# A change to a kernel

A Trainium2 kernel in Tile for eight cores. Each change is traced through the code before it is run; then its result is given, and at the end why.

## The inputs

From the reference program:

~~~python
kernel_name = 'mk_adaln_d1_jaxref_r8_d9799a'
~~~

The reference program's inputs, by name, type and shape, before any split over the cores:

~~~text
L0_attn_x: bfloat16 [8, 512, 128]
L0_attn_Wq: bfloat16 [128, 1024]
L0_attn_Wk: bfloat16 [128, 1024]
L0_attn_Wv: bfloat16 [128, 1024]
L0_attn_Wo: bfloat16 [1024, 128]
L0_attn_rel_emb: bfloat16 [32, 16]
L0_ffn_gate_w: bfloat16 [2, 128]
L0_ffn_w1: bfloat16 [2, 128, 512]
L0_ffn_b1: bfloat16 [2, 512]
L0_ffn_w2: bfloat16 [2, 512, 128]
L0_ffn_b2: bfloat16 [2, 128]
L0_ffn_sw1: bfloat16 [128, 512]
L0_ffn_sb1: bfloat16 [512]
L0_ffn_sw2: bfloat16 [512, 128]
L0_ffn_sb2: bfloat16 [128]
L0_c: bfloat16 [8, 128]
L0_wmod: bfloat16 [128, 768]
~~~

## The kernel

This version passes the check below.

~~~python
import numpy as np
import ml_dtypes
from concourse import mybir
import concourse.bass as bass
from concourse.kernels.custom_comms.mesh import tile_mesh_allgather_device
BF = mybir.dt.bfloat16
HF = mybir.dt.float16
F32 = mybir.dt.float32
AF = mybir.ActivationFunctionType
ALU = mybir.AluOpType
AX = mybir.AxisListType
BUCKET_STARTS = [0, 1, 2, 3, 4, 5, 6, 7, 8, 12, 16, 23, 32, 46, 64, 91]
ALPHA = 3.5
POOL_STEPS = (0, 1, 3, 5, 9, 11, 13)
DVE_STEPS = (2, 4, 6, 8, 10, 12, 14)
def input_shard_spec():
    b = ("core_a", "core_b", "hbm")
    return {"L0_attn_x": (b, None, None), "L0_c": (b, None)}
def _bucket(d):
    n = -d
    base = 16 if n < 0 else 0
    n = abs(n)
    return base + sum(1 for s in BUCKET_STARTS[1:] if n >= s)
def kernel(tc, ins, outs):
    nc = tc.nc
    x_d, c_d = ins["L0_attn_x"], ins["L0_c"]
    out_d = outs[0]
    groups = [list(range(8))]
    E = mybir.EngineType
    oh = np.zeros((32, 512 + 128), np.float32)
    for i in range(511):
        oh[_bucket(255 - i), i] += 1.0
        oh[15, i] -= 1.0
    oh[31, 512:] += 1.0
    oh[15, 512:] -= 1.0
    oh_d = nc.inline_tensor(oh.astype(ml_dtypes.bfloat16), name="oh_tab")
    eye = np.eye(128, dtype=np.float32)
    rev = np.kron(np.eye(2), np.eye(64)[::-1])
    idh_d = nc.inline_tensor(np.concatenate([eye, rev], 1).astype(np.float16), name="idh_tab")
    idb_d = nc.inline_tensor(eye.astype(ml_dtypes.bfloat16), name="idb_tab")
    with tc.sbuf_pool(name="const", bufs=1) as cp, tc.sbuf_pool(name="work", bufs=2) as wp, \
            tc.psum_pool(name="ps", bufs=1) as ps, tc.manual_schedule(engines={E.PE, E.Activation, E.DVE, E.Pool, E.SP}):
        def mm(out, lhsT, rhs, start, stop, **kw):
            return nc.tensor.matmul(out, lhsT, rhs, start=start, stop=stop, **kw)
        def misc(shape, dtype=F32):
            return ps.tile(shape, dtype, name="m", tag="m", bufs=4)
        def big(shape=(128, 1024), dtype=F32):
            return ps.tile(list(shape), dtype, name="S", tag="S", bufs=2)
        x = cp.tile([128, 2, 2, 128], BF, name="x")
        ccol = cp.tile([128, 1], BF, name="ccol")
        idhr = cp.tile([128, 256], HF, name="idhr")
        idh = idhr[:, 0:128]
        wmod = cp.tile([128, 6, 128], BF, name="wmod")
        wk = cp.tile([128, 1024], BF, name="wk")
        wq = cp.tile([128, 1024], BF, name="wq")
        wv = cp.tile([128, 1024], BF, name="wv")
        idb = cp.tile([128, 128], BF, name="idb")
        rel = cp.tile([32, 16], BF, name="rel")
        oht = cp.tile([32, 640], BF, name="oht")
        rows = cp.tile([14, 128], BF, name="rows")
        nc.sync.dma_start(out=x[:], in_=x_d[0].rearrange("(h p b) d -> p h b d", p=128, b=2))
        nc.sync.dma_start(out=ccol[:], in_=c_d.rearrange("o d -> d o"))
        nc.sync.dma_start(out=idhr[:], in_=idh_d[:, :])
        nc.sync.dma_start(out=rel[:], in_=ins["L0_attn_rel_emb"][:, :])
        nc.sync.dma_start(out=oht[:], in_=oh_d[:, :])
        nc.sync.dma_start(out=wmod[:], in_=ins["L0_wmod"].rearrange("k (s d) -> k s d", s=6))
        nc.sync.dma_start(out=wk[:], in_=ins["L0_attn_Wk"][:, :])
        nc.sync.dma_start(out=wq[:], in_=ins["L0_attn_Wq"][:, :])
        nc.sync.dma_start(out=wv[:], in_=ins["L0_attn_Wv"][:, :])
        nc.sync.dma_start(out=idb[:], in_=idb_d[:, :])
        b1z = cp.tile([128, 1536], BF, name="b1z")
        nc.gpsimd.memset(b1z[:], 0.0)
        nc.gpsimd.dma_start(out=b1z[0:1, 0:1024], in_=ins["L0_ffn_b1"].rearrange("(o e) h -> o (e h)", o=1))
        nc.gpsimd.dma_start(out=b1z[0:1, 1024:1536], in_=ins["L0_ffn_sb1"].rearrange("(o h) -> o h", o=1))
        wsrc = cp.tile([128, 512], BF, name="wsrc")
        nc.vector.memset(wsrc[:], 0.0)
        epsc = cp.tile([128, 1], F32, name="epsc")
        nc.vector.memset(epsc[:], 1e-5)
        nc.scalar.preload_act_table_set("natural_log_exp_and_others")
        ones = cp.tile([128, 128], BF, name="ones")
        nc.gpsimd.memset(ones[:], 1.0)
        ones2 = cp.tile([128, 256], BF, name="ones2")
        nc.gpsimd.memset(ones2[:], 1.0)
        v = cp.tile([128, 4, 16, 65], HF, name="v")
        nc.gpsimd.memset(v[:, :, :, 64:65], 1.0)
        tiny = cp.tile([128, 1], F32, name="tiny")
        nc.gpsimd.memset(tiny[:], 1e-30)
        nc.gpsimd.dma_start(out=rows[0:8, :], in_=ins["L0_ffn_b1"].rearrange("e (c p) -> (e c) p", p=128))
        nc.gpsimd.dma_start(out=rows[8:12, :], in_=ins["L0_ffn_sb1"].rearrange("(c p) -> c p", p=128))
        nc.gpsimd.dma_start(out=rows[12:14, :], in_=ins["L0_ffn_gate_w"][:, :])
        wps_ = [big()]
        def warm(n, w=512):
            for _ in range(n):
                mm(wps_[0][:, 0:w], wsrc[:, 0:128], wsrc[:, 0:w], True, True)
        def ln_stats(blocks, tag):
            n = len(blocks)
            st = wp.tile([128, n, 6], F32, name="st" + tag)
            mv = wp.tile([128, n, 2], F32, name="mv" + tag)
            for i, b in enumerate(blocks):
                nc.vector.bn_stats(st[:, i, :], b)
            for i, b in enumerate(blocks):
                nc.vector.bn_aggr(mv[:, i, :], st[:, i, :])
            return mv
        def ln_rstd(mv, n, tag):
            lv = wp.tile([128, n, 1], F32, name="lv" + tag)
            nc.scalar.activation(lv[:], mv[:, :, 1:2], AF.Ln, bias=epsc[:])
            rs = wp.tile([128, n, 1], F32, name="rs" + tag)
            nc.scalar.activation(rs[:], lv[:], AF.Exp, scale=-0.5)
            return rs
        en = cp.tile([128, 1], F32, name="en")
        sg = cp.tile([128, 1], F32, name="sg")
        shl = cp.tile([128, 2], BF, name="shl")
        xn = cp.tile([128, 4, 128], HF, name="xn")
        modc = cp.tile([128, 4], F32, name="modc")
        ca1, cb1, sa, sb = (modc[:, j:j + 1] for j in range(4))
        hT = cp.tile([128, 512], HF, name="hT")
        def xnorm(eng, h, b, mv, rs):
            eng.tensor_scalar(xn[:, 2 * h + b, :], x[:, h, b, :], mv[:, b, 0:1], rs[:, b, :], ALU.subtract, ALU.mult)
        hTr = cp.tile([128, 512], HF, name="hTr")
        hp_ = {}
        def hperm(h, rev):
            t = hp_[h, rev] = misc([128, 2, 128])
            for b in range(2):
                mm(t[:, b ^ rev, :], xn[:, 2 * h + b, :], idhr[:, rev * 128:rev * 128 + 128], True, True)
        def hmod(h, rev):
            dst = (hTr if rev else hT)[:, h * 256:(h + 1) * 256].rearrange("k (p b) -> k b p", b=2)
            if rev:
                nc.scalar.activation(dst, hp_[h, rev][:], AF.Identity, bias=sa, scale=ca1)
            else:
                nc.vector.tensor_scalar(dst, hp_[h, rev][:], ca1, sa, ALU.mult, ALU.add)
        sq = cp.tile([128, 2, 8, 8], F32, name="sq")
        sqr = cp.tile([128, 16], BF, name="sqr")
        def squares(i):
            w = (wk, wq)[i]
            nc.scalar.activation(sq[:, i], w[:].rearrange("k (p s f) -> k p s f", p=8, f=16)[:, :, :, 0], AF.Square)
        warm(7)
        modc_p = misc([128, 4])
        mv0 = ln_stats([x[:, 0, b, :] for b in range(2)], "1")
        rs0 = ln_rstd(mv0, 2, "1")
        nc.scalar.activation(en[:], ccol[:], AF.Exp, scale=-1.0)
        mv1 = ln_stats([x[:, 1, b, :] for b in range(2)], "1")
        xnorm(nc.vector, 0, 0, mv0, rs0)
        nc.vector.tensor_scalar(en[:], en[:], 1.0, None, ALU.add)
        xnorm(nc.vector, 0, 1, mv0, rs0)
        nc.vector.reciprocal(sg[:], en[:])
        nc.vector.tensor_tensor(shl[:, 0:1], sg[:], ccol[:], ALU.mult)
        nc.vector.scalar_tensor_tensor(shl[:, 1:2], ccol[:], sg[:], shl[:, 0:1], ALU.mult, ALU.subtract)
        rs1 = ln_rstd(mv1, 2, "1")
        K = {}
        rep = K["rep"] = cp.tile([128, 2, 128], BF, name="rep")
        for t in range(2):
            nc.gpsimd.tensor_copy(rep[:, t, :], shl[:, t:t + 1].to_broadcast([128, 128]))
        L_p = misc([16, 512])
        mm(L_p[:, 0:511], rel[:], oht[:, 0:511], True, True)
        L = cp.tile([16, 512], BF, name="L")
        EL = cp.tile([16, 512], BF, name="EL")
        nc.scalar.activation(EL[:, 0:511], L_p[:, 0:511], AF.Exp)
        warm(2)
        squares(0)
        xnorm(nc.vector, 1, 0, mv1, rs1)
        xnorm(nc.vector, 1, 1, mv1, rs1)
        hperm(0, 1)
        hperm(0, 0)
        for j, sl in enumerate((1, 4, 0, 3)):
            for t in range(2):
                mm(modc_p[:, j:j + 1], wmod[:, sl, :], shl[:, t:t + 1], t == 0, t == 1)
        nc.vector.tensor_scalar(modc[:, 0:2], modc_p[:, 0:2], 1.0, None, ALU.add)
        nc.vector.tensor_copy(modc[:, 2:4], modc_p[:, 2:4])
        hperm(1, 1)
        hperm(1, 0)
        hmod(0, 1)
        hmod(0, 0)
        squares(1)
        hmod(1, 1)
        hmod(1, 0)
        L_dram = nc.dram_tensor("L_dram", [16, 512], BF)
        E_dram = nc.dram_tensor("E_dram", [16, 512], BF)
        T_ = lambda on: {p: cp.tile([128, 2, 346], BF, name=f"T{on:d}{p}") for p in range(8)
                         if any(p == s % 8 and on == (s in POOL_STEPS + DVE_STEPS) for s in range(16))}
        TE, TL = T_(True), T_(False)
        def load_T(d, p, src):
            nc.sync.dma_start(out=d[p][:], in_=bass.AP(src, 2 * p * 512, [[1, 128], [512, 2], [1, 346]]))
        wo = cp.tile([128, 8, 128], BF, name="wo")
        w1 = cp.tile([128, 3, 512], BF, name="w1")
        w2 = cp.tile([128, 12, 128], BF, name="w2")
        b2 = cp.tile([1, 3, 128], BF, name="b2")
        QT = [[None, None] for _ in range(8)]
        KT = [None] * 8
        def proj_k(p, halves=None, pool=misc):
            if KT[p] is None:
                KT[p] = cp.tile([128, 512], HF, name=f"KT{p}")
            for c in (halves or [slice(0, 512)]):
                t = pool([128, 512])
                mm(t[:, c], wk[:, p * 128:(p + 1) * 128], hTr[:, c], True, True)
                nc.vector.tensor_copy(KT[p][:, c], t[:, c])
        def proj_q(p, hf, copy=None, pool=misc):
            t = pool([128, 256])
            mm(t[:], wq[:, p * 128:(p + 1) * 128], hT[:, hf * 256:hf * 256 + 256], True, True)
            QT[p][hf] = cp.tile([128, 256], HF, name=f"QT{p}_{hf}")
            (copy or nc.vector.tensor_copy)(QT[p][hf][:], t[:])
        def proj_v(b, i, copy=None):
            t = misc([128, 512])
            mm(t[:], hTr[:, b * 128:(b + 1) * 128], wv[:, i * 512:(i + 1) * 512], True, True)
            (copy or nc.vector.tensor_copy)(v[:, b, i * 8:(i + 1) * 8, 0:64], t[:].rearrange("k (h d) -> k h d", d=64))
        ed = cp.tile([128, 16, 1], F32, name="ed")
        vp = cp.tile([128, 2, 16, 65], HF, name="vp")
        R = cp.tile([128, 2, 8, 4], F32, name="R")
        nshift = cp.tile([128, 8], F32, name="nshift")
        BAND = [{}, {}]
        for hf in range(2):
            for kb in range(4):
                lo = max(hf * 256, (kb - 1) * 128)
                hi = min(hf * 256 + 256, kb * 128 + 218)
                if hi > lo:
                    BAND[hf][kb] = (lo - hf * 256, lo - kb * 128 + 128, hi - lo)
        ctxn = [cp.tile([128, 2, 1024], HF, name=f"ctxn{h}") for h in range(2)]
        NS = 16
        St, Pt = {}, {}
        def scores(s, j):
            hf, p = divmod(s, 8)
            S = St[s, j] = big()
            for i in range(2):
                kb = 2 * j + i
                for h in range(2):
                    r = slice(64 * h, 64 * h + 64)
                    mm(S[:, h * 512 + i * 256:h * 512 + i * 256 + 256], KT[p][r, kb * 128:(kb + 1) * 128], QT[p][hf][r, :],
                       i == 0, False, tile_position=(64 * h, 0), skip_group_check=True)
        def bias(s, j):
            hf, p = divmod(s, 8)
            if s in POOL_STEPS or s in DVE_STEPS:
                return
            S = St[s, j]
            for h in range(2):
                for i in range(2):
                    kb = 2 * j + i
                    if kb in BAND[hf]:
                        q0, t0, w = BAND[hf][kb]
                        o = h * 512 + i * 256 + q0
                        mm(S[:, o:o + w], idb[:], TL[p][:, h, t0:t0 + w], False, True, skip_group_check=True)
        def expo(s, j):
            P = Pt[s, j] = wp.tile([128, 2, 2, 256], BF, name="P", tag="P", bufs=8)
            nc.scalar.activation(P[:].rearrange("k a b q -> k (a b q)"), St.pop((s, j))[:], AF.Exp, bias=nshift[:, s % 8:s % 8 + 1])
        def mult(s, j):
            hf, p = divmod(s, 8)
            eng = nc.gpsimd if s in POOL_STEPS else nc.vector
            if s in POOL_STEPS or s in DVE_STEPS:
                for i in range(2):
                    if 2 * j + i in BAND[hf]:
                        q0, t0, w = BAND[hf][2 * j + i]
                        band = Pt[s, j][:, :, i, q0:q0 + w]
                        eng.tensor_tensor(band, band, TE[p][:, :, t0:t0 + w], ALU.mult)
        def ctx(s):
            hf, p = divmod(s, 8)
            C = misc([128, 4, 65])
            Ps = [Pt.pop((s, 0)), Pt.pop((s, 1))]
            for qb in range(2):
                for h in range(2):
                    for kb in range(4):
                        vt = vp[:, kb - 2] if (kb > 2 * hf + qb + 1) else v[:, kb]
                        mm(C[:, qb * 2 + h, :], Ps[kb // 2][:, h, kb % 2, qb * 128:(qb + 1) * 128], vt[:, 2 * p + h, :],
                           kb == 0, kb == 3)
            nc.vector.reciprocal(R[:, hf, p, :], C[:, :, 64])
            nc.vector.tensor_tensor(
                ctxn[hf][:, :, p * 128:(p + 1) * 128].rearrange("k q (h d) -> k q h d", h=2),
                C[:, :, 0:64].rearrange("k (q h) d -> k q h d", q=2),
                R[:, hf, p, :].rearrange("k (q h o) -> k q h o", q=2, o=1).to_broadcast([128, 2, 2, 64]), ALU.mult)
        def late_a():
            rT_p = misc([128, 14], BF)
            nc.tensor.transpose(rT_p[:], rows[:], idb[0:14, 0:14])
            rT = K["rT"] = cp.tile([128, 14], F32, name="rT")
            nc.vector.tensor_copy(rT[:], rT_p[:])
            ng = cp.tile([128, 1], F32, name="ng")
            g0r = K["g0r"] = cp.tile([128, 2, 128], BF, name="g0r")
            nc.gpsimd.tensor_copy(g0r[:, 0, :], rT[:, 12:13].to_broadcast([128, 128]))
            nc.gpsimd.tensor_scalar(ng[:], rT[:, 13:14], -1.0, None, ALU.mult)
            nc.gpsimd.tensor_copy(g0r[:, 1, :], ng[:].to_broadcast([128, 128]))
            g_p = misc([128, 2, 128])
            for s in range(2):
                for t in range(2):
                    mm(g_p[:, s, :], K["rep"][:, t, :], wmod[:, 2 + 3 * s, :], t == 0, t == 1)
            graw = K["graw"] = cp.tile([128, 256], F32, name="graw")
            nc.vector.tensor_copy(graw[:], g_p[:].rearrange("k a d -> k (a d)"))
        def late_b():
            lo = cp.tile([128, 256], F32, name="lo")
            ga = K["ga"] = cp.tile([128, 256], F32, name="ga")
            g = K["graw"][:]
            nc.vector.tensor_scalar(lo[:], g, -0.25, None, ALU.min)
            nc.vector.scalar_tensor_tensor(ga[:], g, 0.25, lo[:], ALU.max, ALU.subtract)
            nc.vector.scalar_tensor_tensor(ga[:], g, 0.0, ga[:], ALU.is_ge, ALU.mult)
            nc.vector.tensor_tensor(ga[:], ga[:], lo[:], ALU.add)
        def late_c():
            ga = K["ga"]
            wos = K["wos"] = cp.tile([128, 8, 128], BF, name="wos")
            nc.gpsimd.tensor_tensor(wos[:], wo[:], ga[:, 0:128].unsqueeze(1).to_broadcast([128, 8, 128]), ALU.mult)
        def late_d():
            ga = K["ga"]
            w2s = K["w2s"] = cp.tile([128, 12, 128], BF, name="w2s")
            nc.gpsimd.tensor_tensor(w2s[:], w2[:], ga[:, 128:256].unsqueeze(1).to_broadcast([128, 12, 128]), ALU.mult)
        def late_e():
            bt = misc([128, 128])
            for e in range(3):
                mm(bt[:], ones[0:1, :], b2[:, e, :], e == 0, e == 2)
            b2r = K["b2r"] = cp.tile([128, 128], F32, name="b2r")
            nc.vector.tensor_tensor(b2r[:], bt[:], K["ga"][:, 128:256], ALU.mult)
        ctxT = [cp.tile([128, 8, 256], HF, name=f"ctxT{h}") for h in range(2)]
        W = [{}, {}]
        def tr(hf, p0, n, copy=None, pool=misc):
            tp = pool([128, n, 256], HF)
            for i in range(n):
                for qb in range(2):
                    nc.tensor.transpose(tp[:, i, qb * 128:(qb + 1) * 128],
                                        ctxn[hf][:, qb, (p0 + i) * 128:(p0 + i + 1) * 128], idh[:])
            (copy or nc.vector.tensor_copy)(ctxT[hf][:, p0:p0 + n, :], tp[:])
        def attn_out(hf, pairs=range(8)):
            w = W[hf]
            if 0 in pairs:
                w["o_p"] = misc([128, 2, 128])
            for p in pairs:
                for b in range(2):
                    mm(w["o_p"][:, b, :], ctxT[hf][:, p, b::2], K["wos"][:, p, :], p == 0 and b == 0, False, skip_group_check=True)
        def x1_stats(hf):
            w = W[hf]
            for b in range(2):
                mm(w["o_p"][:, b, :], idb[:], x[:, hf, b, :], False, True, skip_group_check=True)
            st = wp.tile([128, 2, 6], F32, name="st2", tag="st2")
            w["mv"] = wp.tile([128, 2, 2], F32, name="mv2", tag="mv2")
            for b in range(2):
                nc.vector.bn_stats(st[:, b, :], w["o_p"][:, b, :])
            for b in range(2):
                nc.vector.bn_aggr(w["mv"][:, b, :], st[:, b, :])
        def x1_keep(hf):
            w = W[hf]
            x1b = w["x1b"] = wp.tile([128, 2, 128], F32, name="x1b", tag="x1b")
            nc.vector.tensor_tensor(x1b[:], w["o_p"][:], K["b2r"][:].unsqueeze(1).to_broadcast([128, 2, 128]), ALU.add)
        def ln2_rstd(hf):
            W[hf]["rs"] = ln_rstd(W[hf]["mv"], 2, "2")
        def ln2_norm(hf):
            w = W[hf]
            w["n2"] = wp.tile([128, 2, 128], HF, name="n2", tag="n2")
            for b in range(2):
                nc.vector.tensor_scalar(w["n2"][:, b, :], w["o_p"][:, b, :], w["mv"][:, b, 0:1], w["rs"][:, b, :], ALU.subtract, ALU.mult)
        def ln2_mod(hf):
            w = W[hf]
            h2_p = misc([128, 256], HF)
            for b in range(2):
                nc.tensor.transpose(h2_p[:, b * 128:(b + 1) * 128], w["n2"][:, b, :], idh[:])
            h2 = w["h2"] = wp.tile([128, 256], HF, name="h2", tag="h2")
            nc.vector.tensor_scalar(h2[:], h2_p[:], cb1, sb, ALU.mult, ALU.add)
            w["hid"] = wp.tile([128, 12, 256], BF, name="hid", tag="hid")
        def gate(hf):
            w = W[hf]
            h2 = w["h2"]
            gd = misc([128, 256])
            for t in range(2):
                mm(gd[:], K["g0r"][:, t, :], h2[:], t == 0, t == 1)
            mk = w["mk"] = wp.tile([128, 2, 256], HF, name="mk", tag="mk")
            nc.vector.scalar_tensor_tensor(mk[:, 0, :], gd[:], 0.0, h2[:], ALU.is_ge, ALU.mult)
            (nc.gpsimd if hf else nc.vector).tensor_tensor(mk[:, 1, :], h2[:], mk[:, 0, :], ALU.subtract)
        def hidden(hf, k, hp, eng, later=None):
            w = W[hf]
            e, ch = divmod(k, 4)
            rhs = w["h2"][:] if e == 2 else w["mk"][:, e, :]
            mm(hp, w1[:, e, ch * 128:(ch + 1) * 128], rhs, True, True)
            rT = K["rT"]
            def relu():
                if eng is nc.scalar:
                    nc.scalar.activation(w["hid"][:, k, :], hp, AF.Relu, bias=rT[:, k:k + 1])
                else:
                    nc.vector.tensor_scalar(w["hid"][:, k, :], hp, rT[:, k:k + 1], 0.0, ALU.add, ALU.max)
            if later is None:
                relu()
            else:
                later.append(relu)
        def hidden_bias(t, i, k):
            mm(t[:, i, :], b1z[:, k * 128:(k + 1) * 128], ones2[:], i % 2 == 0, False, skip_group_check=True)
        def hidden_sum(hf, t, i, k):
            w = W[hf]
            e, ch = divmod(k, 4)
            rhs = w["h2"][:] if e == 2 else w["mk"][:, e, :]
            mm(t[:, i, :], w1[:, e, ch * 128:(ch + 1) * 128], rhs, False, True, skip_group_check=True)
        def hidden_relu(hf, t, i, k, eng):
            o = W[hf]["hid"][:, k:k + 2, :]
            if eng is nc.scalar:
                nc.scalar.activation(o, t[:, i:i + 2, :], AF.Relu)
            else:
                nc.vector.tensor_scalar(o, t[:, i:i + 2, :], 0.0, None, ALU.max)
        ORDER = [8, 9, 10, 11, 0, 1, 2, 3, 4, 5, 6, 7]
        def down(hf, ks=range(12), pool=misc):
            w = W[hf]
            if 0 in ks:
                w["f_p"] = pool([128, 2, 128])
            for n in ks:
                for b in range(2):
                    mm(w["f_p"][:, b, :], w["hid"][:, ORDER[n], b * 128:(b + 1) * 128], K["w2s"][:, ORDER[n], :],
                       n == 0 and b == 0, n == 11, skip_group_check=True)
        def finish(hf):
            w = W[hf]
            w["fin"] = wp.tile([128, 258], BF, name="fin", tag="fin")
            nc.vector.tensor_tensor(w["fin"][:, 0:256].rearrange("k (b d) -> k b d", b=2), w["f_p"][:], w["x1b"][:], ALU.add)
            nc.gpsimd.tensor_copy(w["fin"][:, 256:258], K["badc"][:] if hf else ones[:, 0:2])
        def send(hf):
            n = 2 if hf else 1
            m = 128 // n
            pieces = [wp.tile([m, 8, 258], BF, name=f"every{n}{i}") for i in range(n)]
            with tc.collective(replica_groups=groups, shared_outs=[t[:] for t in pieces], sems=n) as cc:
                incs = [cc.remote_dma_broadcast_einops(t[:], W[hf]["fin"][i * m:(i + 1) * m, :], remote_sem=cc.sems[i], repeat="R p f -> S p R f")
                        for i, t in enumerate(pieces)]
                for i, t in enumerate(pieces):
                    cc.wait_inc(cc.sems[i], incs[i], acquire=[t[:]])
            for i, t in enumerate(pieces):
                t0 = hf * 256 + i * 2 * m
                nc.sync.dma_start(out=out_d[:, t0:t0 + 2 * m, :].rearrange("r (p b) d -> p r (b d)", b=2), in_=t[:, :, 0:256])
            return pieces[0]
        def check_rows():
            mx = wp.tile([128, 2], F32, name="mx")
            nc.vector.tensor_reduce(mx[:, 0:1], R[:], AX.XYZ, ALU.max)
            nc.vector.tensor_reduce(mx[:, 1:2], R[:], AX.XYZ, ALU.min)
            bad = wp.tile([128, 2], BF, name="bad")
            nc.gpsimd.tensor_scalar(bad[:, 0:1], mx[:, 0:1], 1e30, None, ALU.is_gt)
            nc.gpsimd.tensor_scalar(bad[:, 1:2], mx[:, 1:2], 1e-30, None, ALU.is_lt)
            K["bad"] = bad
        def check_sum():
            bad_p = misc([128, 2])
            mm(bad_p[:], ones[:], K["bad"][:], True, True)
            badc = K["badc"] = cp.tile([128, 2], BF, name="badc")
            nc.vector.tensor_copy(badc[:], bad_p[:])
        def exact_attention():
            T = [TL.get(p, TE.get(p)) for p in range(8)]
            for p in range(8):
                if p not in TL:
                    load_T(TE, p, L_dram)
            for h in range(16):
                p, r = h // 2, slice(64 * (h % 2), 64 * (h % 2) + 64)
                for q in range(4):
                    hf, qb = divmod(q, 2)
                    S = misc([128, 512])
                    band = [kb for kb in range(4) if abs(kb - q) <= 1]
                    mm(S[:], QT[p][hf][r, qb * 128:(qb + 1) * 128], KT[p][r, :], True, False, tile_position=(64 * (h % 2), 0), skip_group_check=True)
                    for kb in band:
                        t0 = (q - kb) * 128 + 128
                        w = min(128, 346 - t0)
                        mm(S[0:w, kb * 128:(kb + 1) * 128], T[p][:, h % 2, t0:t0 + w], idb[:], False, kb == band[-1], skip_group_check=True)
                    sb = wp.tile([128, 512], F32, name="xs", tag="xs")
                    far = min(512, (q + 2) * 128)
                    nc.vector.tensor_copy(sb[:, 0:far], S[:, 0:far])
                    if far < 512:
                        nc.vector.tensor_scalar(sb[:, far:512], S[:, far:512], dl[:, h:h + 1], None, ALU.add)
                    m = wp.tile([128, 3], F32, name="xm", tag="xm")
                    nc.vector.tensor_reduce(m[:, 0:1], sb[:], AX.X, ALU.max)
                    nc.vector.tensor_scalar(m[:, 1:2], m[:, 0:1], -1.0, None, ALU.mult)
                    Pq = wp.tile([128, 512], HF, name="xp", tag="xp")
                    nc.scalar.activation(Pq[:], sb[:], AF.Exp, bias=m[:, 1:2])
                    Pt_p = misc([128, 4, 128], HF)
                    for kb in range(4):
                        nc.tensor.transpose(Pt_p[:, kb, :], Pq[:, kb * 128:(kb + 1) * 128], idh[:])
                    Pk = wp.tile([128, 4, 128], HF, name="xk", tag="xk")
                    nc.vector.tensor_copy(Pk[:], Pt_p[:])
                    C = misc([128, 65])
                    for kb in range(4):
                        mm(C[:], Pk[:, kb, :], v[:, kb, h, :], kb == 0, kb == 3)
                    nc.vector.reciprocal(m[:, 2:3], C[:, 64:65])
                    nc.vector.tensor_scalar(ctxn[hf][:, qb, h * 64:(h + 1) * 64], C[:, 0:64], m[:, 2:3], None, ALU.mult)
        def fallback(every):
            cnt = wp.tile([1, 1], F32, name="cnt")
            nc.vector.tensor_reduce(cnt[:], every[0:1, :, 256:258], AX.XYZ, ALU.add)
            cnti = wp.tile([1, 1], mybir.dt.int32, name="cnti")
            nc.vector.tensor_copy(cnti[:], cnt[:])
            rv = nc.values_load(cnti[:], min_val=0, max_val=4096)
            with tc.If(rv > 0):
                exact_attention()
                for hf in range(2):
                    tr(hf, 0, 4)
                    tr(hf, 4, 4)
                    attn_out(hf)
                    x1_stats(hf)
                    x1_keep(hf)
                    ln2_rstd(hf)
                    ln2_norm(hf)
                    ln2_mod(hf)
                    gate(hf)
                    for k in range(12):
                        hp = misc([128, 256])
                        hidden(hf, k, hp[:], nc.vector)
                    down(hf)
                    finish(hf)
                    send(hf)
        def late_t():
            nc.sync.dma_start(out=L_dram[:, 0:511], in_=L[:, 0:511])
            for p in TL:
                load_T(TL, p, L_dram)
        def late_l():
            l_p = misc([16, 512])
            mm(l_p[:, 0:511], rel[:], oht[:, 0:511], True, True)
            nc.vector.tensor_copy(L[:, 0:511], l_p[:, 0:511])
        proj_k(0, [slice(0, 256)])
        proj_q(0, 0, nc.scalar.copy)
        with nc.allow_low_precision(reason="a scale estimate only"):
            nc.vector.tensor_reduce(sqr[:].rearrange("k (a p) -> k a p", a=2), sq[:], AX.X, ALU.add)
        proj_k(0, [slice(256, 512)])
        ss_p = misc([128, 32])
        mm(ss_p[:, 0:16], ones[:], sqr[:], True, True)
        mm(ss_p[:, 16:32], oht[:, 512:640], rel[:], True, True)
        lss = cp.tile([128, 16], F32, name="lss")
        nc.scalar.activation(lss[:], ss_p[:, 0:16], AF.Ln, bias=tiny[:])
        lsum = cp.tile([128, 8], F32, name="lsum")
        nc.vector.tensor_tensor(lsum[:], lss[:, 0:8], lss[:, 8:16], ALU.add)
        nc.scalar.activation(ed[:, :, 0], ss_p[:, 16:32], AF.Exp)
        sgm = cp.tile([128, 8], F32, name="sgm")
        nc.scalar.activation(sgm[:], lsum[:], AF.Exp, scale=0.5)
        nc.vector.tensor_scalar(nshift[:], sgm[:], -ALPHA, None, ALU.mult)
        dl = cp.tile([128, 16], F32, name="dl")
        nc.vector.tensor_copy(dl[:], ss_p[:, 16:32])
        scores(0, 0)
        scores(0, 1)
        expo(0, 0)
        proj_q(1, 0)
        proj_k(1)
        proj_v(0, 0)
        nc.sync.dma_start(out=E_dram[:, 0:511], in_=EL[:, 0:511])
        for p in TE:
            load_T(TE, p, E_dram)
        nc.sync.dma_start(out=wo[:], in_=ins["L0_attn_Wo"].rearrange("(c p) d -> p c d", p=128))
        nc.sync.dma_start(out=w1[:, 0:2, :], in_=ins["L0_ffn_w1"].rearrange("e d h -> d e h"))
        nc.sync.dma_start(out=w1[:, 2, :], in_=ins["L0_ffn_sw1"][:, :])
        late_l()
        late_t()
        nc.sync.dma_start(out=w2[:, 0:8, :], in_=ins["L0_ffn_w2"].rearrange("e (c p) d -> p (e c) d", p=128))
        nc.sync.dma_start(out=w2[:, 8:12, :], in_=ins["L0_ffn_sw2"].rearrange("(c p) d -> p c d", p=128))
        nc.sync.dma_start(out=b2[:, 0:2, :], in_=ins["L0_ffn_b2"].rearrange("(o e) d -> o e d", o=1))
        nc.sync.dma_start(out=b2[:, 2, :], in_=ins["L0_ffn_sb2"].rearrange("(o d) -> o d", o=1))
        def vprime(i):
            for kb in range(2):
                o = vp[:, kb, 8 * i:8 * i + 8]
                nc.gpsimd.tensor_tensor(o, v[:, 2 + kb, 8 * i:8 * i + 8], ed[:, 8 * i:8 * i + 8].to_broadcast([128, 8, 65]), ALU.mult)
        hA = list(ORDER)
        later = []
        def hid(eng=nc.vector):
            hp = misc([128, 256])
            hidden(0, hA.pop(0), hp[:], eng, later if eng is nc.scalar else None)
        K_, Q_, V_ = (lambda p: lambda: proj_k(p)), (lambda p, h: lambda: proj_q(p, h)), (lambda b, i: lambda: proj_v(b, i))
        QA = lambda p: lambda: proj_q(p, 0, nc.scalar.copy)
        fill = {
            0: ([V_(1, 0)], [QA(2), K_(2)]),
            1: ([V_(2, 0), V_(3, 0), lambda: vprime(0)], [Q_(3, 0), K_(3)]),
            2: ([late_a, V_(0, 1)], [QA(4), K_(4)]),
            3: ([V_(1, 1)], [Q_(5, 0), K_(5)]),
            4: ([V_(2, 1), QA(6)], [K_(6), V_(3, 1), lambda: vprime(1)]),
            5: ([Q_(7, 0), K_(7)], []),
            6: ([Q_(0, 1), Q_(1, 1), late_b], [late_c]),
            7: ([Q_(2, 1), lambda: tr(0, 0, 4)], [late_e, late_d]),
            8: ([Q_(3, 1)], [lambda: attn_out(0, range(4))]),
            9: ([Q_(4, 1), lambda: tr(0, 4, 4)], [lambda: attn_out(0, range(4, 8)), lambda: x1_stats(0), lambda: x1_keep(0)]),
            10: ([Q_(5, 1), lambda: ln2_rstd(0)], [lambda: ln2_norm(0)]),
            11: ([Q_(6, 1), lambda: ln2_mod(0)], [lambda: gate(0)]),
            12: ([Q_(7, 1), hid, lambda: hid(nc.scalar)], [hid, lambda: hid(nc.scalar)]),
            13: ([hid], [hid, lambda: hid(nc.scalar)]),
            14: ([lambda: tr(1, 0, 4), lambda: hid(nc.scalar)], [hid, lambda: hid(nc.scalar)]),
            15: ([hid], [hid, lambda: tr(1, 4, 2), lambda: attn_out(1, range(4))]),
        }
        ctx_at = {(s + 2, 1): s for s in range(6)}
        ctx_at.update({(8, 0): 6, (8, 1): 7, (9, 1): 8, (11, 0): 9, (11, 1): 10, (13, 0): 11, (13, 1): 12, (15, 0): 13, (15, 1): 14})
        for u in range(2 * NS):
            s, j = divmod(u, 2)
            if u and u + 1 < 2 * NS:
                scores(*divmod(u + 1, 2))
                bias(*divmod(u + 1, 2))
            if u:
                expo(s, j)
            while later:
                later.pop(0)()
            if s in POOL_STEPS:
                mult(s, j)
            ps_, pj = divmod(u - 1, 2)
            if ps_ in DVE_STEPS:
                mult(ps_, pj)
            if (s, j) in ctx_at:
                ctx(ctx_at[s, j])
            for f in fill[s][j]:
                f()
        while later:
            later.pop(0)()
        ctx(NS - 1)
        attn_out(1, [4, 5])
        down(0, range(4))
        tr(1, 6, 2)
        down(0, range(4, 8))
        attn_out(1, [6, 7])
        x1_stats(1)
        down(0, range(8, 12))
        ln2_rstd(1)
        x1_keep(1)
        finish(0)
        send(0)
        tiles = [big((128, 4, 256)), big((128, 4, 256)), misc([128, 2, 256]), misc([128, 2, 256])]
        where = [(tiles[0], 0), (tiles[0], 2), (tiles[1], 0), (tiles[1], 2), (tiles[2], 0), (tiles[3], 0)]
        for g in range(6):
            for i in range(2):
                hidden_bias(where[g][0], where[g][1] + i, ORDER[2 * g + i])
        ln2_norm(1)
        check_rows()
        ln2_mod(1)
        gate(1)
        for gs in ((0, 1), (2, 3), (4,), (5,)):
            for g in gs:
                for i in range(2):
                    hidden_sum(1, where[g][0], where[g][1] + i, ORDER[2 * g + i])
            for g in gs:
                hidden_relu(1, *where[g], ORDER[2 * g], nc.scalar if g in (0, 1, 4) else nc.vector)
            if gs[0] == 2:
                down(1, range(2))
            if gs[0] == 4:
                check_sum()
                down(1, range(2, 4))
        down(1, range(4, 8))
        down(1, range(8, 12))
        finish(1)
        fallback(send(1))
~~~

## The check

Each version is built for the chip and then run in the instruction-level simulator with its race detector on. The run must end, and the outputs must be finite and agree with the reference within bounds. A version can fail by a data race, a semaphore race, a deadlock, NaN or inf, wrong values, a read of memory that it has not written, or a refusal by the build. The simulator fills memory that was never written with NaN and refuses most reads of bytes that still belong to an earlier tile. Tile gives a tile its slot at its first write; tiles of one tag take their slots in the order in which the code first writes them, while other ready work may be reordered; a deadlock over slots is found when the kernel is built.

## Change 1, to the kernel above

~~~diff
--- before.py
+++ after.py
@@ -238,7 +238,7 @@
                         o = h * 512 + i * 256 + q0
                         mm(S[:, o:o + w], idb[:], TL[p][:, h, t0:t0 + w], False, True, skip_group_check=True)
         def expo(s, j):
-            P = Pt[s, j] = wp.tile([128, 2, 2, 256], BF, name="P", tag="P", bufs=8)
+            P = Pt[s, j] = wp.tile([128, 2, 2, 256], BF, name="P", tag="P", bufs=12)
             nc.scalar.activation(P[:].rearrange("k a b q -> k (a b q)"), St.pop((s, j))[:], AF.Exp, bias=nshift[:, s % 8:s % 8 + 1])
         def mult(s, j):
             hf, p = divmod(s, 8)
@@ -543,8 +543,8 @@
             0: ([V_(1, 0)], [QA(2), K_(2)]),
             1: ([V_(2, 0), V_(3, 0), lambda: vprime(0)], [Q_(3, 0), K_(3)]),
             2: ([late_a, V_(0, 1)], [QA(4), K_(4)]),
-            3: ([V_(1, 1)], [Q_(5, 0), K_(5)]),
-            4: ([V_(2, 1), QA(6)], [K_(6), V_(3, 1), lambda: vprime(1)]),
+            3: ([V_(1, 1), V_(2, 1)], [Q_(5, 0), K_(5)]),
+            4: ([V_(3, 1), QA(6)], [K_(6)]),
             5: ([Q_(7, 0), K_(7)], []),
             6: ([Q_(0, 1), Q_(1, 1), late_b], [late_c]),
             7: ([Q_(2, 1), lambda: tr(0, 0, 4)], [late_e, late_d]),
@@ -557,7 +557,7 @@
             14: ([lambda: tr(1, 0, 4), lambda: hid(nc.scalar)], [hid, lambda: hid(nc.scalar)]),
             15: ([hid], [hid, lambda: tr(1, 4, 2), lambda: attn_out(1, range(4))]),
         }
-        ctx_at = {(s + 2, 1): s for s in range(6)}
+        ctx_at = {(3, 1): 0, (4, 0): 2, (4, 1): 1, (5, 1): 4, (6, 0): 3, (7, 1): 5}
         ctx_at.update({(8, 0): 6, (8, 1): 7, (9, 1): 8, (11, 0): 9, (11, 1): 10, (13, 0): 11, (13, 1): 12, (15, 0): 13, (15, 1): 14})
         for u in range(2 * NS):
             s, j = divmod(u, 2)
@@ -568,15 +568,24 @@
                 expo(s, j)
             while later:
                 later.pop(0)()
-            if s in POOL_STEPS:
+            if s in POOL_STEPS and s != 1:
                 mult(s, j)
+            if (s, j) == (2, 0):
+                mult(1, 0)
+                mult(1, 1)
+            if (s, j) == (4, 1):
+                vprime(1)
             ps_, pj = divmod(u - 1, 2)
             if ps_ in DVE_STEPS:
                 mult(ps_, pj)
+            if s < 6:
+                for f in fill[s][j]:
+                    f()
             if (s, j) in ctx_at:
                 ctx(ctx_at[s, j])
-            for f in fill[s][j]:
-                f()
+            if s >= 6:
+                for f in fill[s][j]:
+                    f()
         while later:
             later.pop(0)()
         ctx(NS - 1)
~~~

### Trace

1. Hunks in order.
   - `expo`: tag "P" goes from 8 to 12 slots of SBUF.
   - `fill`: V_(2,1) moves from (4,0) to (3,0), and V_(3,1) from (4,1) to (4,0). `vprime(1)` leaves the table. These touch `v`, tag "m" in PSUM, and `vp`.
   - `ctx_at`: steps 0 to 5 run as 0, 2, 1, 4, 3, 5 at (3,1), (4,0), (4,1), (5,1), (6,0), (7,1).
   - Loop: `mult(1,0)` and `mult(1,1)` move to (2,0), and `vprime(1)` is issued at (4,1). Fills come before `ctx` for s < 6 and after it for s >= 6.

2. Space. One P tile is 2·2·256 elements of 2 bytes, so 2048 bytes per partition, and growth is 4·2048 = 8192 bytes. The const pool adds up to about 97.7 thousand bytes: `T` tiles 8·1408, `KT` 8192, `QT` 8192, `ctxn` 8192, `ctxT` 8192, `v` 8320, `vp` 4160 and the rest. The work pool holds P 24576, `hid` 2·6144, the three `every` names at 2·4128 each, fallback tiles of about 8.2 thousand, and smaller ones, about 78 thousand in all. The total is near 176 thousand bytes. The Trainium skill's SBUF page gives about 208 KiB usable, 212992 bytes, so the margin is tens of KiB. PSUM pools are unchanged: "S" is 2 slots of 2 banks and "m" is 4 slots of one bank, 8 banks in total.

3. Does every P tile get a slot? With u = 2s + j, `expo` at u writes tile u; tile 0 is written before the loop. At u=7, `expo(3,1)` is the eighth live tile and nothing has been freed. `ctx(0)` then leaves 6. At u=8 there are 7 live, and `ctx(2)` leaves 5. At u=9 there are 6, and `ctx(1)` leaves 4. At u=11 there are 6, and `ctx(4)` leaves 4. At u=12 there are 5, and `ctx(3)` leaves 3. At u=15 there are 6, and `ctx(5)` leaves 4. The peak of 8 is under 12.

4. Could out-of-order release still close a cycle if slots rotate strictly? Tile n would then wait for tile n-12. Tile 12 (u=12) needs step 0, consumed at u=7. Tile 14 needs step 1, consumed at u=9. Tile 16 needs step 2, consumed at u=8. Tile 18 needs step 3, consumed at u=12. Tile 20 needs step 4, consumed at u=11. Tile 22 needs step 5, consumed at u=15. Tile 24 needs step 6, consumed at u=16. Tile 28 needs step 8, consumed at u=19. Tile 30 (u=30) needs step 9, consumed at (11,0), u=22. Each release precedes its demand in code order under either policy.

5. Is any `ctx` lost or doubled? The first dictionary has values 0, 2, 1, 4, 3, 5 and the update has 6 to 14. The keys do not collide: the first set ends at (7,1) and the second starts at (8,0). `ctx(NS - 1)` covers 15. `Pt.pop` meets each key once.

6. Step 1's mult. `if s in POOL_STEPS and s != 1` skips u=2 and u=3. At u=4 both halves run on `nc.gpsimd`, since 1 is in POOL_STEPS. `Pt[1,0]` was written at u=2 and `Pt[1,1]` at u=3, and both are popped only at u=9. `ctx(1)` is issued after the multiplications, so PE's read depends on Pool's write. TE[1] exists because 1 is in POOL_STEPS, and its load is issued before the loop.

7. Do the other multiplications precede their `ctx`? Step 0 is multiplied at u=0,1 and consumed at 7. Step 2 (DVE) is multiplied at u=5,6 and consumed at 8. Step 3 (Pool) at 6,7 and consumed at 12. Step 4 (DVE) at 9,10 and consumed at 11. Step 5 (Pool) at 10,11 and consumed at 15. Step 6 (DVE) at 13,14 and consumed at 16. Step 7 has no mult; its band comes from `bias` and TL[7]. None is left behind its consumer.

8. Head data of `v` and `vp`. `ctx(0)` to `ctx(3)` use heads 0 to 7. V_(0,0) is issued before the loop, V_(1,0) at u=0, V_(2,0), V_(3,0) and `vprime(0)` at u=2, all before u=7. Heads 8 to 15 first matter at `ctx(4)`, u=11. V_(0,1) is issued at u=4, V_(1,1) and V_(2,1) at u=6, and V_(3,1) at u=8. `vprime(1)` comes at u=9, above the fill call. Does it read `v[:, 3, 8:16]` unwritten? No: fill[4][0] has run in the previous trip. Column 64 comes from `nc.gpsimd.memset(v[:, :, :, 64:65], 1.0)`.

9. Operands of the moved Pool work. `vprime` takes `v` and `ed`, both SBUF, and `mult` takes P and TE, both SBUF. Pool touches no PSUM. The two halves of step 1 are different tiles and share no bytes. `vprime(1)` reads what DVE wrote, a tracked cross-engine dependency. Each Pool core reads and writes its own partitions here, so the Q7 staleness hazard does not apply.

10. Scores inputs. `scores(u+1)` runs at u. K_(3) and Q_(3,0) are issued at s=1 and needed at u=5. K_(6) is issued at (4,1), u=9, and QA(6) at (4,0), u=8; `scores(6,0)` is issued at u=11. K_(7) is issued at u=10 and needed at u=13. Each is present.

11. Tag "m". Could putting fills before `ctx` at s < 6 hold all four slots? Each `proj_*` matmul is followed by its copy, and each C by its reciprocal and multiply, before the next allocation in code. `late_a` behaves likewise: `rT_p` and `g_p` are copied out within it. The long-lived `o_p` starts at (8,1), where the order `ctx` then fill is kept. No "m" cycle arises, and the two-slot "S" sequence is untouched. Within C the group flags are unchanged, and two live tiles never share a bank.

12. Transposes. `tr(0,0,4)` at (7,0), u=14, needs `ctxn[0]` pairs 0 to 3, complete with `ctx(3)` at u=12. `tr(0,4,4)` at (9,0), u=18, needs pairs 4 to 7; `ctx(7)` is at u=17. `R` columns are separate for each p, and `check_rows` runs after all of them. `ctx(5)` at (7,1) stays ahead of `late_e`.

13. Weighing. The arithmetic is unchanged; only the order moves. Races are covered by the tracked dependencies, and slots by the counts above. The riskiest new access is `ctx(4)` at u=11 reading heads 8 and 9 of `vp`, closed by `if (s, j) == (4, 1): vprime(1)` after V_(3,1) in fill[4][0]. Next is `ctx(1)` reading the late-multiplied P, closed by the block at (2,0). The builder's handling of `manual_schedule` is not printed, but code order satisfies every dependency. The forecast is a pass.

Verdict before the run: it passes the check (chance of passing: 92 in 100).

### Result

The version passed the check.

## Why change 1 passed

A near version read memory that it had not written, or went out of bounds:

~~~text
concourse.bass_interp.WorkerFailure: Worker process crashed during simulation: 1 (exit code 1), 2 (exit code 1), 3 (exit code 1), 4 (exit code 1), 5 (exit code 1), 6 (exit code 1), 7 (exit code 1), 8 (exit code 1)
Worker 1 raised RuntimeError: Attempt to read data for sbuf tensor v_139 (id: 22) accessed memory that's partially uninitialized
(The other workers' errors are in this exception's `raised`, and on stderr.)
~~~

From that version to this one:

~~~diff
--- before.py
+++ after.py
@@ -574,5 +574,5 @@
                 mult(1, 0)
                 mult(1, 1)
-            if (s, j) == (4, 0):
+            if (s, j) == (4, 1):
                 vprime(1)
             ps_, pj = divmod(u - 1, 2)
~~~

The place where it could most easily have broken is `vprime(1)`, now called in the loop body above the fill call. It reads `v[:, 2 + kb, 8 * i:8 * i + 8]` with i = 1 and kb = 0, 1: blocks 2 and 3, heads 8 to 15, all 65 columns. The initial memset fills only column 64; columns 0 to 63 come from V_(2,1), in the fill of (3,0) at u=6, and V_(3,1), in the fill of (4,0) at u=8.

The deciding rule: a read that needs a write's data must follow that write in issue order, because dependency tracking cannot order a read behind a write issued later. `if (s, j) == (4, 1)` puts `vprime(1)` at u=9, one trip after V_(3,1).

The near version tests `(4, 0)`. In that same trip the guard stands above `for f in fill[s][j]: f()`, so block 3, heads 8 to 15, still has columns 0 to 63 unwritten. The message calls `v_139` "partially uninitialized" and names no instruction; the pair is pinned by the single differing line.

The late end holds too: `ctx(4)`, the first consumer of `vp` heads 8 and 9, is issued at u=11, after `vprime(1)`.

The trace in hindsight. The forecast was right. Step 8 decided it: it asked whether `vprime(1)` reads unwritten `v` and closed this with fill[4][0] having run in the previous trip, exactly the line that the near version undoes.

The count "8·1408" in step 2 holds: only steps 7 and 15 lie outside both step lists, so TE holds p = 0 to 6 and TL holds 7 alone, eight tiles. The total stays tens of KiB under the limit.

The recounts of live P tiles (peak 8 at u=7) and of the release trips hold. The pass settles the doubt about `manual_schedule` for the build and simulator only; a chip was not run.

To carry over. When a consumer moves out of a fill table into the loop body, check on which side of that trip's fill call it stands, and that every block and head it reads was written by an earlier call.
